# A change to a kernel

A Trainium2 kernel in Tile for eight cores. Each change is traced through the code before it is run; then its result is given, and at the end why.

## The inputs

From the reference program:

~~~python
kernel_name = 'mk_metaformer_d1_conv_nhwc512_7bcb44'
~~~

The reference program's inputs, by name, type and shape, before any split over the cores:

~~~text
x: bfloat16 [64, 14, 14, 512]
L0_conv_Wu: bfloat16 [512, 1024]
L0_conv_bu: bfloat16 [1024]
L0_conv_Wv: bfloat16 [512, 1024]
L0_conv_bv: bfloat16 [1024]
L0_conv_Wo: bfloat16 [1024, 512]
L0_conv_bo: bfloat16 [512]
L0_conv_rpe_pos_w: bfloat16 [2, 512]
L0_conv_rpe_pos_b: bfloat16 [512]
L0_conv_rpe_w1: bfloat16 [512, 512]
L0_conv_rpe_b1: bfloat16 [512]
L0_conv_rpe_w2: bfloat16 [512, 512]
L0_conv_rpe_b2: bfloat16 [512]
L0_conv_rpe_w3: bfloat16 [512, 512]
L0_conv_rpe_b3: bfloat16 [512]
L0_conv_rpe_out_w: bfloat16 [512, 1024]
L0_conv_rpe_out_b: bfloat16 [1024]
L0_ffn_fc1_w: bfloat16 [2048, 512]
L0_ffn_fc1_b: bfloat16 [2048]
L0_ffn_fc2_w: bfloat16 [256, 2048]
L0_ffn_fc2_b: bfloat16 [256]
~~~

## The kernel

This version passes the check below.

~~~python
from contextlib import ExitStack
import numpy as np
import ml_dtypes
import concourse.tile as tile
from concourse import bass, mybir
from concourse.kernels.custom_comms.mesh import (
    tile_mesh_allgather_device,
    tile_mesh_alltoall_device,
)
from concourse.libnrt import (
    PhysicalAddress,
    get_dma_mask_from_physical,
    logical_to_physical_core_id,
)
BF = mybir.dt.bfloat16
F32 = mybir.dt.float32
AF = mybir.ActivationFunctionType
OP = mybir.AluOpType
GROUPS = [list(range(8))]
ALL = ("core_a", "core_b", "hbm")
NPOS = 92
TOK = 1568
NT = 7
NP = 112
NS = 5
def rank_on_chip(arm, r):
    return logical_to_physical_core_id(
        arm.logical - arm.logical % 8 + r, arm.node_id_4, trn_type="TRN2"
    )
def input_shard_spec():
    return {
        "x": (ALL, None, None, None),
        "L0_ffn_fc1_w": (ALL, None),
        "L0_ffn_fc2_w": (None, ALL),
    }
def _consts():
    ident = np.eye(128, dtype=np.float32)
    sel = np.zeros((128, 128), np.float32)
    sel[:64, :64] = np.eye(64)
    sel[64:, 64:] = np.eye(64)
    half = 0.5 * ident
    neg = -0.5 * ident
    n, m = 256, 512
    pos = np.linspace(0.0, 1.0, m, dtype=np.float32) * np.float32(n - 1)
    i0 = np.clip(np.floor(pos).astype(np.int32), 0, n - 2)
    w = pos - i0.astype(np.float32)
    interp = np.zeros((m, n), np.float32)
    interp[np.arange(m), i0] += 1.0 - w
    interp[np.arange(m), i0 + 1] += w
    interp = interp.reshape(4, 128, 256).transpose(1, 0, 2).reshape(128, 1024)
    mats = np.concatenate([ident, sel, half, neg, interp], axis=1)
    q = np.minimum(np.arange(8 * NPOS), 27 * 27 - 1)
    yy, xx = 13 - q // 27, 13 - q % 27
    post = np.stack([yy, xx, np.ones_like(yy)]).astype(np.float32)
    gam = (0.999 ** (np.abs(yy) + np.abs(xx))).astype(np.float32)
    return (
        mats.astype(ml_dtypes.bfloat16),
        post.astype(ml_dtypes.bfloat16),
        gam.reshape(8 * NPOS, 1),
    )
def kernel(tc: tile.TileContext, ins: dict, outs: list) -> None:
    nc = tc.nc
    out = outs[0]
    ins = {k: v[tuple(slice(None) for _ in v.shape)] for k, v in ins.items()}
    out = out[:, :, :, :]
    mats, post, gam = _consts()
    mats_d = nc.inline_tensor(mats, name="c_mats")
    post_d = nc.inline_tensor(post, name="c_post")
    gam_d = nc.inline_tensor(gam, name="c_gam")
    A_d = nc.dram_tensor("a_all", (8 * NPOS, 128), BF)
    W_d = nc.dram_tensor("w_all", (8, 128, 1024), BF)
    with (
        tc.tile_pool(name="cst", bufs=1) as cst,
        tc.tile_pool(name="reg", bufs=1) as reg,
        tc.tile_pool(name="wk", bufs=2) as wk,
        ExitStack() as psum,
        tc.manual_schedule(engines={mybir.EngineType.PE}),
    ):
        pp = psum.enter_context(tc.tile_pool(name="ps", bufs=3, space=bass.MemoryType.PSUM))
        pp1 = psum.enter_context(tc.tile_pool(name="ps1", bufs=2, space=bass.MemoryType.PSUM))
        def bank(name):
            return pp1.tile([128, 512], F32, name=name, tag="bank")
        def bank16(name):
            return pp1.tile([128, 1024], BF, name=name, tag="bank")
        def bank2(name):
            return pp.tile([128, 2, 512], F32, name=name, tag="bank2")
        XNT, WU, WV, U, T, VS, VA = np.cumsum(
            [0, 12544, 8192, 8192, 25088, 75264, 32768]
        ).tolist()
        def at(shape, dt, off, name):
            return reg.tile(shape, dt, name=name, offset=int(off))
        mm = nc.tensor.matmul
        mhalf = cst.tile([128, 2], F32, name="mhalf")
        nc.gpsimd.memset(mhalf[:], -0.5)
        halfs = cst.tile([1, 128], BF, name="halfs")
        nc.vector.memset(halfs[:], 0.5)
        idle = cst.tile([128, 512], BF, name="idle")
        nc.vector.memset(idle[:], 0.0)
        def keep_busy(n):
            pw_ = bank("idle_ps")
            for _ in range(n):
                mm(pw_[:], lhsT=idle[:, 0:128], rhs=idle[:], start=True, stop=True)
        pid = nc.sync.partition_id()
        mat = cst.tile([128, 1536], BF, name="mat")
        ident, sel = mat[:, 0:128], mat[:, 128:256]
        halfI, negI = mat[:, 256:384], mat[:, 384:512]
        interp = mat[:, 512:1536].rearrange("p (k c) -> p k c", k=4)
        x_sb = at([NP, NT, 2, 512], BF, VA, "x_sb")
        xv = ins["x"].flatten().rearrange("(t p e c) -> p t e c", t=NT, p=NP, e=2)
        posT = cst.tile([3, NPOS], BF, name="posT")
        gamt = cst.tile([NPOS, 1], F32, name="gamt")
        pw = at([3, 512], BF, T + 56320, "pw")
        wv = at([128, 4, 1024], BF, WV, "wv")
        wu = at([128, 4, 1024], BF, WU, "wu")
        wvv = ins["L0_conv_Wv"].rearrange("(k p) f -> p k f", p=128)
        junk0 = cst.tile([1, 2], BF, name="junk0")
        nc.scalar.dma_start(out=x_sb[:, 0], in_=xv[:, 0])
        nc.sync.dma_start(out=x_sb[:, 1], in_=xv[:, 1])
        nc.scalar.dma_start(out=mat[:, 0:512], in_=mats_d[:, 0:512])
        nc.scalar.dma_start(out=wv[:, 0:2], in_=wvv[:, 0:2])
        nc.scalar.dma_start(out=wv[:, 2:4], in_=wvv[:, 2:4])
        nc.scalar.activation(junk0[:], mhalf[0:1, :], AF.Silu)
        nc.sync.dma_start(out=posT[:], in_=post_d[:, bass.ds(pid * NPOS, NPOS)])
        nc.sync.dma_start(out=pw[0:2, :], in_=ins["L0_conv_rpe_pos_w"])
        nc.sync.dma_start(
            out=pw[2:3, :], in_=ins["L0_conv_rpe_pos_b"].rearrange("(o f) -> o f", o=1)
        )
        rw, rb = [], []
        for i in (1, 2, 3):
            rw.append(at([128, 4, 512], BF, T + 28672 + 4096 * (i - 1), f"rw{i}"))
            rb.append(at([NPOS, 512], BF, T + 57344 + 1024 * (i - 1), f"rb{i}"))
        row = at([128, 4, 1024], BF, T + 40960, "row")
        rob = at([NPOS, 1024], BF, T + 60416, "rob")
        def load_rw(i):
            nc.sync.dma_start(
                out=rw[i - 1][:],
                in_=ins[f"L0_conv_rpe_w{i}"].rearrange("(k p) f -> p k f", p=128),
            )
        def load_rb(i):
            nc.sync.dma_start(
                out=rb[i - 1][:], in_=ins[f"L0_conv_rpe_b{i}"].partition_broadcast(NPOS)
            )
        bvt = cst.tile([98, 1024], BF, name="bvt")
        load_rw(1)
        nc.sync.dma_start(out=x_sb[:, 2:4], in_=xv[:, 2:4])
        nc.sync.dma_start(out=bvt[:], in_=ins["L0_conv_bv"].partition_broadcast(98))
        load_rb(1)
        load_rw(2)
        load_rb(2)
        load_rw(3)
        load_rb(3)
        nc.sync.dma_start(out=x_sb[:, 4:7], in_=xv[:, 4:7])
        nc.sync.dma_start(
            out=row[:],
            in_=ins["L0_conv_rpe_out_w"].rearrange("(k p) f -> p k f", p=128),
        )
        nc.sync.dma_start(out=rob[:], in_=ins["L0_conv_rpe_out_b"].partition_broadcast(NPOS))
        nc.sync.dma_start(out=gamt[:], in_=gam_d[bass.ds(pid * NPOS, NPOS), :])
        f1 = at([128, 2, 512], BF, VA + 28672, "f1")
        nc.sync.dma_start(
            out=f1[:], in_=ins["L0_ffn_fc1_w"].rearrange("(b p) c -> p b c", p=128)
        )
        f2 = at([128, 2, 256], BF, VA + 30720, "f2")
        nc.sync.dma_start(
            out=f2[:], in_=ins["L0_ffn_fc2_w"].rearrange("(b p) h -> p b h", p=128)
        )
        nc.sync.dma_start(out=mat[:, 512:1536], in_=mats_d[:, 512:1536])
        nc.sync.dma_start(
            out=wu[:], in_=ins["L0_conv_Wu"].rearrange("(k p) f -> p k f", p=128)
        )
        brow = cst.tile([24, 128], BF, name="brow")
        nc.sync.dma_start(
            out=brow[0:8, :], in_=ins["L0_conv_bu"].rearrange("(m p) -> m p", p=128)
        )
        nc.sync.dma_start(
            out=brow[8:24, :], in_=ins["L0_ffn_fc1_b"].rearrange("(m p) -> m p", p=128)
        )
        b2 = cst.tile([1, 256], BF, name="b2")
        nc.sync.dma_start(
            out=b2[:], in_=ins["L0_ffn_fc2_b"].rearrange("(o f) -> o f", o=1)
        )
        def ln_stats(src, eps):
            stat = wk.tile([NP, 2, 6], F32, name="stat")
            mv = wk.tile([NP, 2, 4], F32, name="mv")
            for e in range(2):
                nc.vector.bn_stats(stat[:, e, :], src[:, e, :])
            for e in range(2):
                nc.vector.bn_aggr(mv[:, e, 0:2], stat[:, e, :])
            nc.vector.tensor_scalar(mv[:, :, 2], mv[:, :, 1], eps, None, OP.add)
            nc.gpsimd.tensor_tensor(mv[:, :, 2], mv[:, :, 2], mhalf[0:NP, :], OP.pow)
            return mv
        def ln_shift(mv):
            nc.vector.scalar_tensor_tensor(
                mv[:, :, 3], mv[:, :, 0], -1.0, mv[:, :, 2], OP.mult, OP.mult
            )
        xn = at([NP, NT, 2, 512], BF, VA + 14336, "xn")
        xnT = at([128, 4, TOK], BF, XNT, "xnT")
        mvs = {}
        def norm_stats(t):
            mvs[t] = ln_stats(x_sb[:, t], 1e-6)
        def norm_tile(t):
            mv = mvs[t]
            ln_shift(mv)
            nc.vector.tensor_scalar(
                xn[:, t, 0, :], x_sb[:, t, 0, :], mv[:, 0, 2:3], mv[:, 0, 3:4], OP.mult, OP.add
            )
            nc.scalar.activation(
                xn[:, t, 1, :], x_sb[:, t, 1, :], AF.Identity, bias=mv[:, 1, 3:4], scale=mv[:, 1, 2:3]
            )
        def norm_flip(t):
            tp = bank16("xtp")
            tpv = tp[:, 0:896].rearrange("p (k e n) -> p k e n", k=4, e=2)
            for e in range(2):
                for k in range(4):
                    nc.tensor.transpose(
                        tpv[:, k, e, :], xn[:, t, e, k * 128 : (k + 1) * 128], ident[0:NP, 0:NP]
                    )
            dst = xnT[:, :, t * 224 : (t + 1) * 224].rearrange("p k (n e) -> p k e n", e=2)
            nc.scalar.copy(dst, tpv)
        a_src = at([NPOS, 8, 128], BF, T + 62464, "a_src")
        def rpe_steps():
            r = bank("r0")
            mm(r[0:NPOS, :], lhsT=posT[:], rhs=pw[:], start=True, stop=True)
            yield
            rs = None
            for i in range(4):
                if rs is None:
                    rr = r[0:NPOS, :]
                else:
                    rrt = at([NPOS, 512], F32, T + 64512 + 2048 * (i % 2), "rr")
                    rr = rrt[:]
                    nc.vector.scalar_tensor_tensor(
                        rr, r[0:NPOS, :], rs[:], rb[i - 1][:], OP.mult, OP.add
                    )
                hh = at([NPOS, 512], BF, T + 68608 + 1024 * (i % 2), "hh")
                nc.vector.tensor_scalar(hh[:], rr, 0.0, None, OP.max)
                junk = at([NPOS, 512], BF, T + 70656, "junk")
                rs = wk.tile([NPOS, 1], F32, name="rs")
                nc.scalar.activation(
                    junk[:], rr, AF.Square, scale=float(512**-0.5), accum_out=rs[:]
                )
                nc.gpsimd.tensor_scalar(rs[:], rs[:], 1e-6, None, OP.add)
                nc.gpsimd.tensor_tensor(rs[:], rs[:], mhalf[0:NPOS, 0:1], OP.pow)
                yield
                tp = bank16("rtp")
                for k in range(4):
                    nc.tensor.transpose(
                        tp[:, k * NPOS : (k + 1) * NPOS],
                        hh[:, k * 128 : (k + 1) * 128],
                        ident[0:NPOS, 0:NPOS],
                    )
                hT = at([128, 4, NPOS], BF, T + 71680 + 736 * (i % 2), "hT")
                nc.vector.tensor_copy(
                    hT[:], tp[:, 0 : 4 * NPOS].rearrange("p (k n) -> p k n", k=4)
                )
                yield
                if i < 3:
                    r = bank("r")
                    for k in range(4):
                        mm(r[0:NPOS, :], lhsT=hT[:, k, :], rhs=rw[i][:, k, :], start=(k == 0), stop=(k == 3))
                    yield
            rsg = wk.tile([NPOS, 1], F32, name="rsg")
            nc.vector.tensor_tensor(rsg[:], rs[:], gamt[:], OP.mult)
            robg = at([NPOS, 1024], BF, T + 53248, "robg")
            nc.scalar.mul(robg[:], rob[:], gamt[:])
            for n in range(2):
                pa = bank("pa")
                for k in range(4):
                    mm(
                        pa[0:NPOS, :],
                        lhsT=hT[:, k, :],
                        rhs=row[:, k, n * 512 : (n + 1) * 512],
                        start=(k == 0),
                        stop=(k == 3),
                    )
                nc.vector.scalar_tensor_tensor(
                    a_src[:, 4 * n : 4 * n + 4, :].rearrange("p s c -> p (s c)"),
                    pa[0:NPOS, :],
                    rsg[:],
                    robg[:, n * 512 : (n + 1) * 512],
                    OP.mult,
                    OP.add,
                )
            tile_mesh_alltoall_device(
                tc, A_d[:, :], a_src[:], "R p S c -> S (R p) c", replica_groups=GROUPS
            )
            for i in range(7):
                src = bass.AP(
                    tensor=A_d[:, :].tensor,
                    offset=i * 27 * 128,
                    ap=[[128, 14], [27 * 128, 21], [1, 14 * 128]],
                )
                nc.sync.dma_start(
                    out=tt[i * 14 : (i + 1) * 14].rearrange("p (s q) c -> p s (q c)", s=21), in_=src
                )
            yield
        wsrc = cst.tile([128, 1024], BF, name="wsrc")
        biasT = cst.tile([128, 24], F32, name="biasT")
        def fold_ffn():
            fT = cst.tile([128, 4, 256], BF, name="fT")
            fp = bank16("fp")
            fpv = fp[:].rearrange("p (k h) -> p k h", k=4)
            for k in range(4):
                for hb in range(2):
                    nc.tensor.transpose(
                        fpv[:, k, hb * 128 : (hb + 1) * 128], f1[:, hb, k * 128 : (k + 1) * 128], ident
                    )
            nc.scalar.copy(fT[:], fpv)
            fq = bank16("fq")
            for hb in range(2):
                for ob in range(2):
                    nc.tensor.transpose(
                        fq[:, hb * 256 + ob * 128 : hb * 256 + ob * 128 + 128],
                        f2[:, ob, hb * 128 : (hb + 1) * 128],
                        ident,
                    )
            nc.scalar.mul(wsrc[:, 512:1024], fq[:, 0:512], 0.5)
            yield
            fo = bank("fo")
            for blk in range(2):
                for k in range(4):
                    mm(
                        fo[:, blk * 256 : (blk + 1) * 256],
                        lhsT=interp[:, k, blk * 128 : (blk + 1) * 128],
                        rhs=fT[:, k, :],
                        start=(k == 0),
                        stop=(k == 3),
                    )
            nc.scalar.copy(wsrc[:, 0:512], fo[:])
            yield
            biasp = bank("biasp")
            mm(biasp[:, 0:24], lhsT=brow[:], rhs=ident[0:24, 0:24], start=True, stop=True)
            nc.vector.tensor_copy(biasT[:], biasp[:, 0:24])
            yield
        v_src = at([98, 8, 2048], BF, VS, "v_src")
        v_all = at([98, 8, 2048], BF, VA, "v_all")
        vsv = v_src[:].rearrange("p s (j c) -> p s j c", j=16)
        pvs = {}
        def v_half(i):
            b, h, n = i // 4, i // 2 % 2, i % 2
            if n == 0:
                pvs[0] = bank2("pv")
            pv = pvs[0]
            for k in range(4):
                mm(
                    pv[0:98, n, :],
                    lhsT=xnT[:, k, b * 196 + h * 98 : b * 196 + h * 98 + 98],
                    rhs=wv[:, k, n * 512 : (n + 1) * 512],
                    start=(k == 0),
                    stop=(k == 3),
                )
            if n == 0:
                return
            vpre = wk.tile([98, 1024], BF, name="vpre")
            nc.vector.tensor_add(
                vpre[:], pv[0:98].rearrange("p n c -> p (n c)"), bvt[:]
            )
            nc.scalar.activation(
                vsv[:, :, b * 2 + h, :], vpre[:].rearrange("p (s c) -> p s c", s=8), AF.Silu
            )
        u = at([128, NT, 8, 224], BF, U, "u")
        def u_block(m):
            for t0, n in ((0, 4), (4, 3)):
                pu = bank2("pu")
                step = 256 if n == 4 else 288
                puv = pu[:].rearrange("p a b -> p (a b)")[:, 0 : (n - 1) * step + 224]
                puv = bass.AP(
                    tensor=puv.tensor, offset=puv.offset, ap=[puv.ap[0], [step, n], [1, 224]]
                )
                for j in range(2):
                    w = min(2, n - 2 * j)
                    lo = (t0 + 2 * j) * 224
                    for k in range(4):
                        mm(
                            puv[:, 2 * j : 2 * j + w, :],
                            lhsT=wu[:, k, m * 128 : (m + 1) * 128],
                            rhs=xnT[:, k, lo : lo + w * 224],
                            start=(k == 0),
                            stop=(k == 3),
                        )
                nc.scalar.activation(
                    u[:, t0 : t0 + n, m, :], puv, AF.Silu, bias=biasT[:, m : m + 1]
                )
        tt = at([98, 21 * 14, 128], BF, T, "tt")
        rpe = rpe_steps()
        step = lambda: next(rpe, None)
        fold = fold_ffn()
        fstep = lambda: next(fold)
        S, N, F = (
            lambda t: lambda: norm_stats(t),
            lambda t: lambda: norm_tile(t),
            lambda t: lambda: norm_flip(t),
        )
        plan = {
            0: [N(1), step],
            1: [F(1), S(2), step],
            3: [step, N(2)],
            4: [step],
            6: [F(2), step, S(3)],
            7: [step],
            8: [step],
            9: [N(3)],
            10: [F(3), step, S(4)],
            11: [step],
            12: [step, N(4)],
            14: [step, S(5)],
            15: [F(4), N(5)],
            17: [F(5), S(6)],
            19: [N(6)],
            21: [F(6)],
            24: [fstep],
            27: [fstep],
            29: [fstep],
        }
        with tc.manual_schedule(engines={mybir.EngineType.PE}):
            norm_stats(0)
            keep_busy(12)
            step()
            norm_stats(1)
            norm_tile(0)
            keep_busy(4)
            norm_flip(0)
            step()
            step()
            keep_busy(2)
            for i in range(32):
                for f in plan.get(i, ()):
                    f()
                v_half(i)
            while step():
                pass
        tile_mesh_alltoall_device(tc, v_all[:], v_src[:], replica_groups=GROUPS)
        tile_mesh_allgather_device(
            tc, W_d[:, :, :], wsrc[:], "R p f -> S R p f", replica_groups=GROUPS
        )
        psum.close()
        pp = psum.enter_context(tc.tile_pool(name="ps_b", bufs=4, space=bass.MemoryType.PSUM))
        for m in range(4):
            u_block(m)
        xr = [at([NP, 4, 2, 512], BF, WV, "xr0"), at([NP, 3, 2, 512], BF, VS + 25088, "xr1")]
        nc.sync.dma_start(out=xr[1][:], in_=xv[:, 4:7])
        nc.sync.dma_start(out=xr[0][:], in_=xv[:, 0:4])
        bot = cst.tile([NP, 512], BF, name="bot")
        nc.sync.dma_start(out=bot[:], in_=ins["L0_conv_bo"].partition_broadcast(NP))
        yc = at([128, 196, 64], BF, VS, "yc")
        vav = v_all[:].rearrange("p r (b j) -> p (r b) j", b=8)
        for g in range(16):
            pc = bank2("pc")
            pcv = pc[:, :, 0:392].rearrange("p a (c q) -> p a c q", c=2)
            for cc in range(4):
                c = 4 * g + cc
                for h in range(2):
                    for hi in range(2):
                        mm(
                            pcv[hi * 64 : (hi + 1) * 64, cc // 2, cc % 2, :],
                            lhsT=vav[:, :, h * 128 + c + 64 * hi],
                            rhs=tt[:, 98 * h : 98 * h + 196, c + 64 * hi],
                            start=(h == 0),
                            stop=(h == 1),
                        )
            dst = yc[:, :, 4 * g : 4 * g + 4].rearrange("p q (a c) -> p a c q", a=2)
            if g % 2 == 0:
                nc.vector.tensor_copy(dst, pcv)
            else:
                nc.scalar.copy(dst, pcv)
        wo = at([128, 8, 512], BF, T + 61440, "wo")
        nc.sync.dma_start(
            out=wo[:], in_=ins["L0_conv_Wo"].rearrange("(k p) f -> p k f", p=128)
        )
        wg = at([128, 8, 1024], BF, T + 45056, "wg")
        nc.sync.dma_start(out=wg[:], in_=W_d[:, :, :].rearrange("r p f -> p r f"))
        xb = at([NP, NT, 2, 512], BF, T + 26624, "xb")
        for t in range(NT):
            for e in range(2):
                nc.gpsimd.tensor_add(xb[:, t, e, :], xr[t // 4][:, t % 4, e, :], bot[:])
        yt = at([128, 64, 196], BF, T, "yt")
        for g in range(14):
            py = bank2("py")
            for a in range(2):
                pyv = py[:, a, 0:448].rearrange("p (q b) -> p q b", q=7)
                for q in range(7):
                    for hi in range(2):
                        mm(
                            pyv[hi * 64 : (hi + 1) * 64, q, :],
                            lhsT=yc[:, 195 - g * 14 - a * 7 - q, :],
                            rhs=sel[:, hi * 64 : (hi + 1) * 64],
                            start=True,
                            stop=True,
                        )
            dst = yt[:, :, g * 14 : (g + 1) * 14].rearrange("p b (a q) -> p a q b", a=2)
            src = py[:, :, 0:448].rearrange("p a (q b) -> p a q b", q=7)
            if g % 7 in (1, 3, 5):
                nc.vector.tensor_copy(dst, src)
            else:
                nc.scalar.copy(dst, src)
        y_all = at([128, 8, TOK], BF, VA, "y_all")
        tile_mesh_alltoall_device(
            tc, y_all[:], yt[:].rearrange("p (s b) q -> p s (b q)", s=8), replica_groups=GROUPS
        )
        for m in range(4, 8):
            u_block(m)
        llT = at([128, 2, 784], BF, T + 69632, "llT")
        outv = out.flatten().rearrange("(r t p f) -> t p r f", r=8, t=NT, p=NP)
        wfs, pos, tns, hTs, mvs = {}, {}, {}, {}, {}
        psum.close()
        pool_po = psum.enter_context(tc.tile_pool(name="ps_po", bufs=2, space=bass.MemoryType.PSUM))
        pool_ph = psum.enter_context(tc.tile_pool(name="ps_ph", bufs=2, space=bass.MemoryType.PSUM))
        pool_pl = psum.enter_context(tc.tile_pool(name="ps_pl", bufs=1, space=bass.MemoryType.PSUM))
        pool_pd = psum.enter_context(tc.tile_pool(name="ps_pd", bufs=1, space=bass.MemoryType.PSUM))
        def gate(t, k0=0, k1=8):
            tl = u[:, t, k0:k1]
            nc.vector.tensor_mul(tl, tl, y_all[:, k0:k1, t * 224 : (t + 1) * 224])
        def wo_half(t, e):
            zt = u[:, t].rearrange("p k (n e) -> p k e n", e=2)
            if e == 0:
                pos[t] = pool_po.tile([128, 2, 512], F32, name="po")
            po = pos[t]
            for k in range(8):
                mm(po[0:NP, e, :], lhsT=zt[:, k, e, :], rhs=wo[:, k, :], start=(k == 0), stop=(k == 7))
            if e == 0:
                return
            wf = at([NP, 2, 512], F32, T + 4096 * (t % 5), "wf")
            nc.vector.tensor_add(wf[:], po[0:NP], xb[:, t])
            mvs[t] = ln_stats(wf, 1e-5)
            wfs[t] = wf
        def norm2(t):
            wf, mv = wfs[t], mvs[t]
            tn = at([NP, 2, 512], BF, T + 20480 + 2048 * (t % 3), "tn")
            ln_shift(mv)
            for h in range(2):
                nc.vector.tensor_scalar(
                    tn[:, h, :], wf[:, h, :], mv[:, h, 2:3], mv[:, h, 3:4], OP.mult, OP.add
                )
            nc.gpsimd.tensor_add(wf[:], wf[:], tn[:])
            tns[t] = tn
        def ll_tile(t):
            tn = tns[t]
            pl = pool_pl.tile([128, 512], F32, name="pl")
            plv = pl[:, 0:224].rearrange("p (b n) -> p b n", b=2)
            for blk in range(2):
                for j in range(4):
                    e, par = j // 2, j % 2
                    lo = blk * 256 + par
                    mm(
                        plv[:, blk, :],
                        lhsT=tn[:, e, lo : lo + 255 : 2],
                        rhs=halfI[0:NP, 0:NP],
                        start=(j == 0),
                        stop=(j == 3),
                    )
            nc.scalar.copy(llT[:, :, t * NP : (t + 1) * NP], plv)
        def fc1(t, m4):
            ts = slice(t * NP, (t + 1) * NP)
            if m4 == 0:
                hTs[t] = at([128, 16, NP], BF, VS + 3584 * (t % 4), "hT2")
            hT2 = hTs[t]
            ph = pool_ph.tile([128, 512], F32, name="ph")
            for m in range(4 * m4, 4 * m4 + 4):
                rr, hb = m // 2, m % 2
                for blk in range(2):
                    lo = blk * 256 + hb * 128
                    mm(
                        ph[:, (m % 4) * NP : (m % 4 + 1) * NP],
                        lhsT=wg[:, rr, lo : lo + 128],
                        rhs=llT[:, blk, ts],
                        start=(blk == 0),
                        stop=(blk == 1),
                    )
            for m in range(4 * m4, 4 * m4 + 4):
                nc.scalar.activation(
                    hT2[:, m, :],
                    ph[:, (m % 4) * NP : (m % 4 + 1) * NP],
                    AF.Gelu,
                    bias=biasT[:, 8 + m : 9 + m],
                )
        def fc2(t):
            ts = slice(t * NP, (t + 1) * NP)
            pd = pool_pd.tile([128, 512], F32, name="pd")
            for m in range(16):
                rr, hb = m // 2, m % 2
                lo = 512 + hb * 256
                mm(pd[0:NP, 0:256], lhsT=hTs[t][:, m, :], rhs=wg[:, rr, lo : lo + 256], start=(m == 0), stop=False)
            mm(pd[0:NP, 0:256], lhsT=halfs[:, 0:NP], rhs=b2[:], start=False, stop=False)
            for blk in range(2):
                mm(
                    pd[0:NP, blk * 128 : (blk + 1) * 128],
                    lhsT=llT[:, blk, ts],
                    rhs=negI,
                    start=False,
                    stop=(blk == 1),
                )
            ot = at([NP, 2, 256, 2], BF, T + 40960 + 2048 * (t % 2), "ot")
            flat = ot[:].rearrange("p e c two -> p (e c two)")
            for e in range(2):
                nc.vector.tensor_tensor(
                    ot[:, e],
                    wfs[t][:, e, :].rearrange("p (c two) -> p c two", two=2),
                    pd[0:NP, 0:256].unsqueeze(2).to_broadcast([NP, 256, 2]),
                    OP.add,
                )
                if t == NT - 1:
                    send_out(t, flat, e * 512, e * 512 + 512, cc.sems[t % NS + e])
            if t < NT - 1:
                send_out(t, flat, 0, 1024, cc.sems[t % NS])
        slots = []
        for off in (XNT, XNT + 14336, VS + 14336, VS + 28672, VS + 43008):
            slots.append(at([NP, 7, 1024], BF, off, "slot")[:])
        def send_out(t, mine, lo, hi, sem):
            for arm in tc.SwitchCoreId([mybir.EngineType.Pool, mybir.EngineType.SP], n=128):
                phys = [rank_on_chip(arm, r) for r in range(8)]
                rank = arm.logical % 8
                masks = [get_dma_mask_from_physical(p, phys[0]) for p in phys]
                if rank:
                    to = PhysicalAddress.from_phys(phys[0])
                    dst = slots[t % NS][:, rank - 1]
                    cc.remote_dma(
                        dst[:, lo:hi],
                        mine[:, lo:hi],
                        remote_sem=sem,
                        pid=to.pnc,
                        routing_id=to.rid,
                        dma_engine_mask=masks[rank],
                    )
                else:
                    nc.sync.dma_start(out=outv[t][:, 0, lo:hi], in_=mine[:, lo:hi])
                    if t % NS == 0:
                        cc.wait_entry_barrier(synchronizes=cc.shared_outs)
                    cc.wait_inc(
                        sem,
                        sum(bin(m).count("1") for m in masks[1:]),
                        acquire=[slots[t % NS][:, :, lo:hi]],
                    )
                    nc.sync.dma_start(out=outv[t][:, 1:8, lo:hi], in_=slots[t % NS][:, :, lo:hi])
        def gather(stream, n, sems):
            return tc.collective(
                replica_groups=GROUPS, shared_outs=slots[0:n], sems=sems, stream=stream
            )
        with tc.manual_schedule(engines={mybir.EngineType.PE, mybir.EngineType.DVE}):
            with gather("a", NS, NS) as cc:
                gate(0, 0, 4)
                gate(0, 4, 8)
                for t in range(1, 5):
                    gate(t)
                wo_half(0, 0)
                wo_half(0, 1)
                gate(5)
                norm2(0)
                wo_half(1, 0)
                wo_half(1, 1)
                gate(6)
                wo_half(2, 0)
                ll_tile(0)
                norm2(1)
                for t in range(5):
                    fc1(t, 0)
                    wo_half(t + 2, 1)
                    fc1(t, 1)
                    if t + 3 < NT:
                        wo_half(t + 3, 0)
                    fc1(t, 2)
                    ll_tile(t + 1)
                    norm2(t + 2)
                    if t:
                        fc2(t - 1)
                    fc1(t, 3)
                fc1(5, 0)
                fc1(5, 1)
                fc2(4)
            with gather("b", 2, 3) as cc:
                fc1(5, 2)
                ll_tile(6)
                fc1(5, 3)
                fc1(6, 0)
                fc1(6, 1)
                fc2(5)
                fc1(6, 2)
                fc1(6, 3)
                fc2(6)
~~~

## The check

Each version is built for the chip and then run in the instruction-level simulator with its race detector on. The run must end, and the outputs must be finite and agree with the reference within bounds. A version can fail by a data race, a semaphore race, a deadlock, NaN or inf, wrong values, a read of memory that it has not written, or a refusal by the build. The simulator fills memory that was never written with NaN and refuses most reads of bytes that still belong to an earlier tile. Tile gives a tile its slot at its first write; tiles of one tag take their slots in the order in which the code first writes them, while other ready work may be reordered; a deadlock over slots is found when the kernel is built. The race detector takes semaphore waits and drains, with what follows from them, as order. Queue order serves between TensorE's matmuls and transposes, except in the row-tile case below; on another engine it does not order a compute instruction's write after an earlier compute instruction's read, whatever the distance. It also counts as data races, when nothing orders them, two engines on one PSUM bank and 32-partition quadrant, reads included; two matmuls from different row tiles of one tiling mode into one bank and quadrant; and two Pool instructions in which different Q7 cores both read or both write the same 16 partitions, the cores being counted from each operand's start partition. A wait on an engine's compute instruction covers its earlier compute instructions. Most reads of SBUF or PSUM bytes last written under another tensor's name are refused, padding included.

## Change 1, to the kernel above

~~~diff
--- before.py
+++ after.py
@@ -114,8 +114,8 @@
         wu = at([128, 4, 1024], BF, WU, "wu")
         wvv = ins["L0_conv_Wv"].rearrange("(k p) f -> p k f", p=128)
         junk0 = cst.tile([1, 2], BF, name="junk0")
-        nc.scalar.dma_start(out=x_sb[:, 0], in_=xv[:, 0])
-        nc.sync.dma_start(out=x_sb[:, 1], in_=xv[:, 1])
+        nc.sync.dma_start(out=x_sb[:, 0], in_=xv[:, 0])
+        nc.scalar.dma_start(out=x_sb[:, 1], in_=xv[:, 1])
         nc.scalar.dma_start(out=mat[:, 0:512], in_=mats_d[:, 0:512])
         nc.scalar.dma_start(out=wv[:, 0:2], in_=wvv[:, 0:2])
         nc.scalar.dma_start(out=wv[:, 2:4], in_=wvv[:, 2:4])
@@ -201,12 +201,20 @@
         def norm_tile(t):
             mv = mvs[t]
             ln_shift(mv)
-            nc.vector.tensor_scalar(
-                xn[:, t, 0, :], x_sb[:, t, 0, :], mv[:, 0, 2:3], mv[:, 0, 3:4], OP.mult, OP.add
-            )
-            nc.scalar.activation(
-                xn[:, t, 1, :], x_sb[:, t, 1, :], AF.Identity, bias=mv[:, 1, 3:4], scale=mv[:, 1, 2:3]
-            )
+            for e in range(2):
+                args = xn[:, t, e, :], x_sb[:, t, e, :]
+                if t < 2:
+                    nc.vector.tensor_scalar(
+                        *args, mv[:, e, 2:3], mv[:, e, 3:4], OP.mult, OP.add
+                    )
+                elif e == 0:
+                    nc.scalar.activation(
+                        *args, AF.Identity, bias=mv[:, e, 3:4], scale=mv[:, e, 2:3]
+                    )
+                else:
+                    nc.gpsimd.tensor_scalar(
+                        *args, mv[:, e, 2:3], mv[:, e, 3:4], OP.mult, OP.add
+                    )
         def norm_flip(t):
             tp = bank16("xtp")
             tpv = tp[:, 0:896].rearrange("p (k e n) -> p k e n", k=4, e=2)
@@ -216,7 +224,11 @@
                         tpv[:, k, e, :], xn[:, t, e, k * 128 : (k + 1) * 128], ident[0:NP, 0:NP]
                     )
             dst = xnT[:, :, t * 224 : (t + 1) * 224].rearrange("p k (n e) -> p k e n", e=2)
-            nc.scalar.copy(dst, tpv)
+            if t:
+                nc.scalar.copy(dst, tpv)
+            else:
+                nc.scalar.copy(dst[:, :, :, 0:56], tpv[:, :, :, 0:56])
+                nc.vector.tensor_copy(dst[:, :, :, 56:112], tpv[:, :, :, 56:112])
         a_src = at([NPOS, 8, 128], BF, T + 62464, "a_src")
         def rpe_steps():
             r = bank("r0")
@@ -392,49 +404,44 @@
             lambda t: lambda: norm_flip(t),
         )
         plan = {
-            0: [N(1), step],
-            1: [F(1), S(2), step],
-            3: [step, N(2)],
-            4: [step],
+            1: [step, step, N(1), S(2)],
+            2: [F(1)],
+            3: [step],
+            4: [step, step, N(2)],
             6: [F(2), step, S(3)],
-            7: [step],
-            8: [step],
-            9: [N(3)],
-            10: [F(3), step, S(4)],
+            7: [step, step],
+            8: [N(3)],
+            9: [step, S(4)],
+            10: [F(3), step, N(4)],
             11: [step],
-            12: [step, N(4)],
-            14: [step, S(5)],
-            15: [F(4), N(5)],
-            17: [F(5), S(6)],
-            19: [N(6)],
-            21: [F(6)],
+            12: [S(5)],
+            14: [F(4), N(5)],
+            16: [F(5), S(6)],
+            18: [N(6)],
+            20: [F(6)],
             24: [fstep],
             27: [fstep],
             29: [fstep],
         }
-        with tc.manual_schedule(engines={mybir.EngineType.PE}):
+        with tc.manual_schedule(engines={mybir.EngineType.DVE}):
             norm_stats(0)
             keep_busy(12)
             step()
             norm_stats(1)
             norm_tile(0)
-            keep_busy(4)
             norm_flip(0)
             step()
-            step()
-            keep_busy(2)
-            for i in range(32):
-                for f in plan.get(i, ()):
-                    f()
-                v_half(i)
-            while step():
-                pass
+        step()
+        for i in range(32):
+            for f in plan.get(i, ()):
+                f()
+            v_half(i)
+        while step():
+            pass
         tile_mesh_alltoall_device(tc, v_all[:], v_src[:], replica_groups=GROUPS)
         tile_mesh_allgather_device(
             tc, W_d[:, :, :], wsrc[:], "R p f -> S R p f", replica_groups=GROUPS
         )
-        psum.close()
-        pp = psum.enter_context(tc.tile_pool(name="ps_b", bufs=4, space=bass.MemoryType.PSUM))
         for m in range(4):
             u_block(m)
         xr = [at([NP, 4, 2, 512], BF, WV, "xr0"), at([NP, 3, 2, 512], BF, VS + 25088, "xr1")]
@@ -501,7 +508,7 @@
             u_block(m)
         llT = at([128, 2, 784], BF, T + 69632, "llT")
         outv = out.flatten().rearrange("(r t p f) -> t p r f", r=8, t=NT, p=NP)
-        wfs, pos, tns, hTs, mvs = {}, {}, {}, {}, {}
+        wfs, pos, sms, hTs, mvs = {}, {}, {}, {}, {}
         psum.close()
         pool_po = psum.enter_context(tc.tile_pool(name="ps_po", bufs=2, space=bass.MemoryType.PSUM))
         pool_ph = psum.enter_context(tc.tile_pool(name="ps_ph", bufs=2, space=bass.MemoryType.PSUM))
@@ -519,7 +526,7 @@
                 mm(po[0:NP, e, :], lhsT=zt[:, k, e, :], rhs=wo[:, k, :], start=(k == 0), stop=(k == 7))
             if e == 0:
                 return
-            wf = at([NP, 2, 512], F32, T + 4096 * (t % 5), "wf")
+            wf = at([NP, 2, 512], F32, T + 4096 * (t % 4), "wf")
             nc.vector.tensor_add(wf[:], po[0:NP], xb[:, t])
             mvs[t] = ln_stats(wf, 1e-5)
             wfs[t] = wf
@@ -532,22 +539,21 @@
                     tn[:, h, :], wf[:, h, :], mv[:, h, 2:3], mv[:, h, 3:4], OP.mult, OP.add
                 )
             nc.gpsimd.tensor_add(wf[:], wf[:], tn[:])
-            tns[t] = tn
+            rows = at([NP, 256, 2], F32, T + 72768, "rows")
+            nc.vector.tensor_add(rows[:].rearrange("p c two -> p (c two)"), tn[:, 0], tn[:, 1])
+            sms[t] = at([NP, 256], BF, T + 16384 + 512 * (t % 2), "blocksum")
+            nc.vector.tensor_add(sms[t][:], rows[:, :, 0], rows[:, :, 1])
         def ll_tile(t):
-            tn = tns[t]
             pl = pool_pl.tile([128, 512], F32, name="pl")
             plv = pl[:, 0:224].rearrange("p (b n) -> p b n", b=2)
             for blk in range(2):
-                for j in range(4):
-                    e, par = j // 2, j % 2
-                    lo = blk * 256 + par
-                    mm(
-                        plv[:, blk, :],
-                        lhsT=tn[:, e, lo : lo + 255 : 2],
-                        rhs=halfI[0:NP, 0:NP],
-                        start=(j == 0),
-                        stop=(j == 3),
-                    )
+                mm(
+                    plv[:, blk, :],
+                    lhsT=sms[t][:, blk * 128 : (blk + 1) * 128],
+                    rhs=halfI[0:NP, 0:NP],
+                    start=True,
+                    stop=True,
+                )
             nc.scalar.copy(llT[:, :, t * NP : (t + 1) * NP], plv)
         def fc1(t, m4):
             ts = slice(t * NP, (t + 1) * NP)
@@ -635,22 +641,24 @@
             return tc.collective(
                 replica_groups=GROUPS, shared_outs=slots[0:n], sems=sems, stream=stream
             )
-        with tc.manual_schedule(engines={mybir.EngineType.PE, mybir.EngineType.DVE}):
+        with tc.manual_schedule(
+            engines={mybir.EngineType.PE, mybir.EngineType.DVE, mybir.EngineType.Pool}
+        ):
+            gate(0, 0, 4)
+            gate(0, 4, 8)
+            for t in range(1, 5):
+                gate(t)
+            wo_half(0, 0)
+            wo_half(0, 1)
+            gate(5)
+            norm2(0)
+            wo_half(1, 0)
+            wo_half(1, 1)
+            gate(6)
+            wo_half(2, 0)
+            ll_tile(0)
+            norm2(1)
             with gather("a", NS, NS) as cc:
-                gate(0, 0, 4)
-                gate(0, 4, 8)
-                for t in range(1, 5):
-                    gate(t)
-                wo_half(0, 0)
-                wo_half(0, 1)
-                gate(5)
-                norm2(0)
-                wo_half(1, 0)
-                wo_half(1, 1)
-                gate(6)
-                wo_half(2, 0)
-                ll_tile(0)
-                norm2(1)
                 for t in range(5):
                     fc1(t, 0)
                     wo_half(t + 2, 1)
~~~

### Trace

1. Hunks in the diff's order.
   - x_sb[:, 0] and x_sb[:, 1] loads swap the SP and ACT queues.
   - norm_tile: tiles 0 and 1 both halves on DVE; later tiles e=0 on ACT, e=1 on Pool.
   - norm_flip(0): the PSUM read is split between ACT and DVE.
   - Plan reordered; the first inner manual_schedule names DVE; two keep_busy calls go.
   - The first psum.close() and pool ps_b go.
   - wf rotates over 4 places; new tiles rows and blocksum; ll_tile uses one matmul per blk.
   - The last manual_schedule adds Pool; the gates, three wo_half groups, norm2(0), ll_tile(0) and norm2(1) move ahead of gather "a".

2. DMA swap. Each load still writes its own x_sb slice under that name, and norm_stats reads it through Tile's dependencies. Only the issuer changes.

3. norm_tile operands. The Pool form is `nc.gpsimd.tensor_scalar(*args, mv[:, e, 2:3], mv[:, e, 3:4], ...)`: x_sb, xn and mv are all SBUF, 112 partitions from 0, and both pointer scalars are F32. Pool may not touch PSUM, and nothing here is PSUM. Every Pool operand starts at partition 0, so core k serves the same 16 partitions throughout. The two halves write disjoint columns of xn.

4. norm_flip(0). Do ACT and DVE read one bank at once? tp is 1024 BF, 2 KiB, one bank, and both copies cover the same quadrants, so an overlap would be a PSUM conflict. The Trainium skill states that reads against reads on one bank and quadrant collide. Tile's bank tracking serializes any same-bank pair of two engines within a tensor, and these two reads are of one tile, `tp`. The bank r is likewise read by `nc.vector.tensor_scalar(hh[:], rr, ...)` and by the ACT Square at i=0. The xnT writes are tokens 0..111 and 112..223: disjoint. Closed by that tracking.

5. Does the reordered plan produce each xnT tile in time? F(0) precedes i=0. v_half(4) reads tokens 196..293 and needs F(1): at i=2. v_half(8) reads 392..489 and needs F(2): at 6. v_half(12) reads 588..685 and needs F(3): at 10. v_half(18) reads 882..979 and needs F(4): at 14. v_half(22) needs F(5): at 16. v_half(26) reads 1274..1371 and needs F(6): at 20. S precedes N precedes F for every t.

6. mv has 2 buffers. S(2) at 1 reuses mv(0), read by N(0) earlier; S(3) at 6 follows N(1) at 1; S(4) at 9 follows N(2) at 4; S(5) at 12 follows N(3) at 8; S(6) at 16 follows N(4) at 10. No slot is demanded before its last reader is written.

7. rpe step count. The generator has 1 + 3*3 + 2 + 1 = 13 yields. Calls: 3 before the loop; then 2 at i=1, 1 at 3, 2 at 4, 1 at 6, 2 at 7, and 1 each at 9, 10, 11, for 14. `while step()` adds one, since `next(rpe, None)` returns None. The thirteenth call, at i=10, sends a_src and loads tt. Complete. fold gets its three calls.

8. PSUM tag "bank", 2 slots. Only r stays live across a yield; xtp, rtp, pa, fp, fq, fo and biasp are consumed in the step that fills them. At the start idle_ps and r0 hold the slots, and xtp takes the one idle_ps frees after its matmuls. At most two are live in code order, so PE order makes no cycle. With DVE in code order too, the block runs stats, shifts, the two writes of xn(0), the flip copy, then hh; each needs only earlier PE work.

9. Removed close. bank2 keeps pp with 3 slots of 2 banks, 6, plus 2 of pp1: 8 banks. pu, pc and py are each written and read in one iteration, so 3 slots serve. The remaining psum.close() frees both pools before po 4, ph 2, pl 1, pd 1.

10. SBUF places in T (75264 bytes). wf now ends at T+16384. blocksum is 512 bytes at T+16384 and T+16896, below tn at T+20480. rows is 2048 bytes at T+72768..74816; llT is 3136 bytes from T+69632, ending exactly at 72768. Earlier holders there, tt and yt, were last read by the convolution and the alltoall, both earlier in code.

11. wf rotation. Iteration t writes wf(t+2) over wf(t-2). fc2(t-2) ran in iteration t-1: at t=2, wf(4) replaces wf(0), read by fc2(0) at t=1; at t=4, wf(6) replaces wf(2), read by fc2(2) at t=3. The fifth place was not needed.

12. blocksum rotation. norm2(2) at t=0 replaces sms(0), which ll_tile(0) read; norm2(6) at t=4 replaces sms(4), read by ll_tile(4) at t=3. rows is one place, written and read on DVE. DVE queue order alone would not serve for its reuse; Tile supplies waits for tile reuse.

13. Values. Old: the sum over e and par of tn at blk*256+par+2i, times 0.5. New: rows adds the two e halves in F32, blocksum adds the pairs, column c=blk*128+i covers 2c and 2c+1. Same sum, with one additional BF rounding before llT, which is BF anyway. Two start=True groups write disjoint columns one after another; the second clears bits, not data.

14. Pool in code order with the collective. Slots 3 and 4 run to VS+57344 = VA+24576, inside y_all (VA..VA+25088). Could the readiness signal block Pool while gate(6) still needs it? norm2(0) needs Pool's pow, and gate(6) follows norm2(0) on DVE, so entry at the old place would have been at risk of a cycle. Now `gate(6)` and `norm2(1)` precede `with gather("a", NS, NS) as cc`, so every tenant's last read precedes entry, among them xnT and wu at u_block(7), xr at the xb adds, yc at the py matmuls, y_all at gate(6).

15. send_out on Pool. Other ranks wait for rank 0's readiness, which now depends only on earlier work. Rank 0 waits for peers' fc2(t), which needs no later Pool work. norm2(t+2) precedes fc2(t-1), so no pow is stuck behind a send that needs it. Gather "b" enters after all seven pows. cc is bound before fc2(0), first called at t=1. The inside of tc.collective is not printed.

16. No fault was found. The riskiest new item is Pool's fixed order around the collective, closed by gate(6) standing before the moved `with gather` line; next is the shared read of xtp, closed by bank tracking. The forecast is a pass, with residual doubt over how the builder orders the collective's unseen Pool instructions.

Verdict before the run: it passes the check (chance of passing: 77 in 100).

### Result

The version passed the check.

## Why change 1 passed

A near version deadlocked:

~~~text
concourse.bass_interp.DeadlockException: Deadlock detected!
Tile slot_1604 (needed by I-1609, InstRemoteDMABroadcastHostgenTriggerAnt from kernel.py::647) is waiting for a slot of tag 'offset=157952 bytes=14336 bufs=1 align_bytes=32' of pool 'reg' (bufs=1); live tiles on the bytes of that tag's free slots: y_all_1499.
Tile slot_1605 (needed by I-1609, InstRemoteDMABroadcastHostgenTriggerAnt from kernel.py::647) is waiting for a slot of tag 'offset=172288 bytes=14336 bufs=1 align_bytes=32' of pool 'reg' (bufs=1); live tiles on the bytes of that tag's free slots: y_all_1499.
[cut]
~~~

From that version to this one:

~~~diff
--- before.py
+++ after.py
@@ -645,19 +645,19 @@
             engines={mybir.EngineType.PE, mybir.EngineType.DVE, mybir.EngineType.Pool}
         ):
+            gate(0, 0, 4)
+            gate(0, 4, 8)
+            for t in range(1, 5):
+                gate(t)
+            wo_half(0, 0)
+            wo_half(0, 1)
+            gate(5)
+            norm2(0)
+            wo_half(1, 0)
+            wo_half(1, 1)
+            gate(6)
+            wo_half(2, 0)
+            ll_tile(0)
+            norm2(1)
             with gather("a", NS, NS) as cc:
-                gate(0, 0, 4)
-                gate(0, 4, 8)
-                for t in range(1, 5):
-                    gate(t)
-                wo_half(0, 0)
-                wo_half(0, 1)
-                gate(5)
-                norm2(0)
-                wo_half(1, 0)
-                wo_half(1, 1)
-                gate(6)
-                wo_half(2, 0)
-                ll_tile(0)
-                norm2(1)
                 for t in range(5):
                     fc1(t, 0)
~~~

The place most likely to break is the entry of gather "a", now that Pool is held in code order. `shared_outs=slots[0:n]` with `NS` gives slots at `VS + 28672` and `VS + 43008`. VS is 129280, so these are offsets 157952 and 172288, the two in the message. `y_all` occupies 162048 to 187136 and overlaps both.

In the near version, I-1609 from the `with gather` line waits for `y_all_1499` to be released. The last reader of `y_all` is `gate(6)`. DVE reaches it only after `norm2(0)`, which needs the Pool `OP.pow` from `ln_stats` in `wo_half(0, 1)`. That pow stood later in code than the entry. The message does not print the engine of I-1609; it is likely Pool, which then could not reach the pow. The build found the cycle, so there was no program.

Here `gate(6)` and every Pool instruction it depends on precede `with gather("a", NS, NS) as cc:`. The slots can be released before the entry needs them.

The starting kernel entered equally early, but its schedule fixed only PE and DVE, so Pool's pow could be moved ahead of the entry. The deciding rule, slot at first write together with a fixed engine order, comes from the check's statement, the code and the message.

The trace in hindsight. The forecast was right. Step 14 decided it: it found that slots 3 and 4 reach into `y_all`, followed `gate(6)` back through `norm2(0)` to Pool's pow, and named the cycle that the near version met. The recounted end, VS+57344 = VA+24576 = 186624, agrees.

Steps 14 and 15 rested on the inside of `tc.collective`, which is not printed; the pass settles that doubt for the simulator. Step 8 assumed that the inner DVE schedule adds to the outer PE one, which the printed lines do not show. The pass does not tell which reading holds. Behaviour on the chip was not run.

To carry over. When an engine is added to `manual_schedule` around a collective, list the tiles under each entry in `shared_outs`. Check that every last read on the newly fixed engine, and any work on that engine which another last read depends on, stands before the collective's entry in code.
